# A change to a kernel

A Trainium2 kernel in raw Bass. Each change is traced through the code before it is run; then its result is given, and at the end why.

## The inputs

From the reference program:

~~~python
kernel_name = 'mk_gps_d2_gnn_r8_07d691'
~~~

The reference program's inputs, by name, type and shape:

~~~text
x: float32 [2000, 256]
src: int32 [64000]
dst: int32 [64000]
edge_attr_128: float32 [64000, 128]
edge_attr_16: float32 [64000, 16]
edge_attr_4: float32 [64000, 4]
edge_weight: float32 [64000]
L0_gnn_w1: float32 [256, 64]
L0_gnn_b1: float32 [64]
L0_gnn_kw1: float32 [128, 32]
L0_gnn_kb1: float32 [32]
L0_gnn_kw2: float32 [32, 4160]
L0_gnn_kb2: float32 [4160]
L0_gnn_w2: float32 [64, 256]
L0_gnn_b2: float32 [256]
L0_gnn_g_in: float32 [256]
L0_gnn_be_in: float32 [256]
L0_gnn_m_in: float32 [256]
L0_gnn_v_in: float32 [256]
L0_gnn_g_msg: float32 [64]
L0_gnn_be_msg: float32 [64]
L0_gnn_m_msg: float32 [64]
L0_gnn_v_msg: float32 [64]
L0_gnn_g_upd: float32 [64]
L0_gnn_be_upd: float32 [64]
L0_gnn_m_upd: float32 [64]
L0_gnn_v_upd: float32 [64]
L0_gnn_g_out: float32 [256]
L0_gnn_be_out: float32 [256]
L0_gnn_m_out: float32 [256]
L0_gnn_v_out: float32 [256]
L0_mix_w_qkv: float32 [256, 768]
L0_mix_b_qkv: float32 [768]
L0_mix_kln_g: float32 [32]
L0_mix_kln_b: float32 [32]
L0_mix_vln_g: float32 [32]
L0_mix_vln_b: float32 [32]
L0_mix_w1: float32 [256, 256]
L0_mix_b1: float32 [256]
L0_mix_w2: float32 [256, 256]
L0_mix_b2: float32 [256]
L0_ffn_weight: float32 [256, 256]
L0_ffn_bias: float32 [256]
L1_gnn_W_up0: float32 [64, 64]
L1_gnn_W_up1: float32 [64, 64]
L1_gnn_M1: float32 [16, 64]
L1_gnn_M2: float32 [64, 64]
L1_gnn_M3: float32 [64, 64]
L1_gnn_M4: float32 [64, 256]
L1_gnn_W_lin0: float32 [64, 64]
L1_gnn_W_lin1: float32 [64, 64]
L1_gnn_Wsc0: float32 [64, 64]
L1_gnn_Wsc1: float32 [64, 64]
L1_gnn_Wc0: float32 [64, 5]
L1_gnn_Wc1: float32 [64, 4]
L1_gnn_WB0: float32 [64, 64]
L1_gnn_WB1: float32 [64, 64]
L1_gnn_gamma0: float32 [64]
L1_gnn_beta0: float32 [64]
L1_gnn_gamma1: float32 [64]
L1_mix_Wqkv: float32 [1536, 256]
L1_mix_Wout: float32 [256, 512]
L1_mix_bout: float32 [256]
L1_ffn_attention_mask: float32 [8, 1, 1, 512]
L1_ffn_wr: float32 [256, 1]
L1_ffn_br: float32 [1]
L1_ffn_w1: float32 [256, 1024]
L1_ffn_b1: float32 [1024]
L1_ffn_w2: float32 [1024, 256]
L1_ffn_b2: float32 [256]
~~~

## The kernel

This version passes the check below. Parts that the changes do not touch are left out, as marked.

~~~python
from contextlib import ExitStack
import concourse.bass as bass
from concourse import mybir
F32 = mybir.dt.float32
I32 = mybir.dt.int32
F32R = mybir.dt.float32r
BF16 = mybir.dt.bfloat16
ALU = mybir.AluOpType
ACT = mybir.ActivationFunctionType
AX = mybir.AxisListType
P = 128
N, D, E = 2000, 256, 64000
NT = (N + P - 1) // P
NPAD = NT * P
# ... lines 15 to 18 left out
H = 64
# ... lines 20 to 25 left out
CH = H + 1 + KH
# ... lines 27 to 38 left out
RBS = ROUNDS + 1
OCT = 8 * P
NSLOT = 3
TQ = 6
# ... lines 43 to 50 stand in the diff
SEL = N // 2 - 1
class Area:
    def __init__(self, tensor, start, end):
        self.tensor, self.at, self.end = tensor, start, end
    def take(self, n):
        a = self.at
        self.at += n
        assert self.at <= self.end, (self.at, self.end)
        return self.tensor[:, a:a + n]
def build(nc, A, out):
    ctx = ExitStack()
    with ctx:
        def sb(name, cols, dt=F32, parts=P):
            return ctx.enter_context(nc.sbuf_tensor(name, [parts, cols], dt))
        def sem(name):
            return ctx.enter_context(nc.semaphore(name))
        arena = sb("arena", ARENA)
        ring = sb("ring", RING)
        XT = sb("XT", 2 * NPAD)[:, :].rearrange("p (k n) -> p k n", k=2)
# ... lines 70 to 81 left out
        ps = ctx.enter_context(nc.psum_tensor("ps", [P, 8, 512], F32))
        sm = Area(small, 0, SMALL)
        ident = sm.take(P)
        iota8 = sm.take(WIN)
        st = sm.take(NT * 6).rearrange("p (t s) -> p t s", s=6)
        mv = sm.take(NT * 2).rearrange("p (t s) -> p t s", s=2)
        var = sm.take(NT)
        std = sm.take(NT)
        rs = sm.take(NT)
# ... lines 91 to 94 left out
        ones = sm.take(P)
# ... lines 96 to 105 left out
        boc = sm.take(2)
        bvec = sm.take(2)
        l1v = sm.take(6).rearrange("p (v c) -> p v c", v=3)
        mvo = sm.take(4).rearrange("p (k s) -> p k s", k=2)
        sto = sm.take(2 * 4 * 6).rearrange("p (k c s) -> p k c s", k=2, c=4)
        ss = sm.take(2)
        nrm = sm.take(2)
        osc = sm.take(2)
        obi = sm.take(2)
        brc = sm.take(1)
        fb1 = sm.take(8)
        wcol = sm.take(NT)
        cnt3 = sm.take(3 * NT).rearrange("p (c t) -> p c t", c=3)
        mw = sm.take(NT)
# ... lines 120 to 125 stand in the diff
            return arena[:, off:off + k * NPAD].rearrange("p (k n) -> p k n", k=k)
        YT = cols(0)
        ROW = rows(4096)
        YROW = rows(8192)
        LT = cols(12288)
        H1T = LT
        MO = cols(4096)
        MT = arena[0:H, 16384:16384 + NPAD]
        EA = arena[:, 8192:9728].rearrange("p (g e) -> p g e", g=3)
        KC = arena[:, 9728:11264].rearrange("p (b g c) -> p b g c", b=3, c=32)
# ... lines 136 to 152 left out
        AFT = r0.take(2 * 160).rearrange("p (b e) -> p b e", b=2)
# ... lines 154 to 185 left out
        acc1 = arena[:, 4096:4096 + NA * NPAD].rearrange("p (h n) -> p h n", h=NA)
        a3 = Area(arena, 4096 + NA * NPAD, 23552)
        G1 = a3.take(NSLOT * 4 * D).rearrange("p (g s c) -> p g s c", g=NSLOT, s=4)
        Q = a3.take(2 * 4 * 8 * H).rearrange("p (g s c) -> p g s c", g=2, s=4)
        EV = a3.take(2 * 9 * H).rearrange("p (g b c) -> p g b c", g=2, c=H)
        SS = a3.take(3 * 8 * 32).rearrange("p (o s k w) -> p o s k w", o=3, s=8, k=4)
        OH = a3.take(8 * WIN).rearrange("p (s w) -> p s w", s=8)
        a3b = Area(arena, 26752, 29824)
        R1 = a3b.take(OCT // 2)
        R2 = a3b.take(OCT // 2)
        R3 = a3b.take(OCT // 2)
# ... lines 197 to 214 stand in the diff
        fb2 = r4.take(256)
        fw1 = ring[:, 0:2048].rearrange("p (k c) -> p k c", k=2)
        fw2 = r4.take(2048).rearrange("p (m c) -> p m c", m=8)
        OUTR = XT.rearrange("p k n -> p (k n)").rearrange("p (t d) -> p t d", d=D)
        junk = XT[:, 0, 0:N]
        mtab = nc.dram_tensor("mtab", [NPAD, H], F32, kind="Internal").ap()
        utab = nc.dram_tensor("utab", [NPAD, D], F32, kind="Internal").ap()
        lod = nc.dram_tensor("lod", [ET], F32, kind="Internal").ap()
        S = {n: sem(n) for n in (
            "s_zero", "s_idx", "s_const", "s_x", "s_w0", "s_lod", "s_lo", "s_npass", "s_dve", "s_span",
            "s_bnvar", "s_bnstd", "s_bn", "s_lt", "s_msg", "s_mt", "s_mtr", "s_mrow", "s_mtab",
            "s_wc", "s_kv", "s_kvc", "s_mx", "s_vstd", "s_kvt", "s_kvm", "s_A", "s_Am",
            "s_G", "s_Gm", "s_bv", "s_bvm", "s_h1", "s_h1e", "s_mm", "s_moe", "s_mo",
            "s_e", "s_relu", "s_tr", "s_rc", "s_mask", "s_seg", "s_oc", "s_aff", "s_ae", "s_con", "s_conc",
            "s_rmw", "s_step", "s_base",
            "s_u", "s_ue", "s_o0", "s_w1", "s_ff", "s_up", "s_upr", "s_utab", "s_w4", "s_fw1",
# ... lines 231 to 239 stand in the diff
        rbl = [sem(f"rbl{k}") for k in range(3)]
        g1l = [sem(f"g1l{k}") for k in range(NSLOT)]
        block = ctx.enter_context(nc.Block())
        NLOAD = {}
        def fills(n, of, slots):
            return len(range(n % slots, of, slots))
        turned = ps[:, 5, 0:32 * NA]
        pick = ident.rearrange("p (t k w) -> p k t w", t=4, k=4)
        def sums(t):
            return turned.rearrange("p (h w) -> p h w", h=NA)[:, :, WIN * t:WIN * t + WIN]
# ... lines 250 to 255 left out
        def _(sp):
# ... lines 257 to 286 left out
            sp.dma_start(LO[:, :], lod.rearrange("(a n) -> a n", a=1).broadcast_to([P, ET])).then_inc(S["s_lo"], 16)
# ... lines 288 to 290 left out
            sp.wait_ge(colT[0], 8)
# ... lines 292 to 298 left out
            sp.wait_ge(S["s_ue"], 4)
            for d_, n_ in ((wkv1.rearrange("p k c -> p (k c)"), "wkv1"), (wq1.rearrange("p k c -> p (k c)"), "wq1"),
                           (woT.rearrange("p k c -> p (k c)"), "woT"), (bu.rearrange("p k c -> p (k c)"), "bu"),
# ... lines 302 to 309 stand in the diff
            sp.dma_start(shv.rearrange("p t k -> p (t k)"), A["sh"]).then_inc(S["s_utab"], 16)
            sp.wait_ge(S["s_upr"], 8)
            sp.dma_start(utab.rearrange("(t p) h -> p t h", p=P), UPR).then_inc(S["s_utab"], 16)
# ... lines 313 to 333 left out
        def _(pool):
# ... lines 335 to 345 left out
            with pool.Fori(0, npass) as j:
                for n in range(NQ):
                    pool.wait_ge(S["s_prod"], j * NQ + n + 1)
                    pool.sem_inc(S["s_step"], 1)
                    for k in range(4):
# ... lines 351 to 354 left out
                        else:
                            pool.dma_start(G1[0:1, n % NSLOT, k, 0:H], mtab[0:1, :]).then_inc(g1l[n % NSLOT], 16)
        @block.scalar
        def _(act):
            def rows_and_std(v):
                if v:
                    for i in range(NT // 2):
                        act.wait_ge(rowT[v], i + 1)
                        act.activation(ROW[:, 2 * i:2 * i + 2, :].rearrange("p t d -> p (t d)"),
                                       ps[:, 4 + i % 4, :], ACT.Copy).then_inc(row[v], 1)
                act.wait_ge(lnvar[v], 1)
                act.activation(std, var, ACT.Sqrt).then_inc(lnstd[v], 1)
            def cols_out(v):
                for i in range(NT // 2):
                    c, k = divmod(i, 2)
                    act.wait_ge(colT[v], i + 1)
                    act.activation(YT[:, k, 512 * c:512 * c + 512], ps[:, i % 4, :], ACT.Copy).then_inc(col[v], 1)
            act.wait_ge(S["s_bnvar"], 1)
            act.activation(bns, bnt, ACT.Sqrt).then_inc(S["s_bnstd"], 1)
            rows_and_std(0)
            cols_out(0)
            act.wait_ge(col[0], 8)
            act.wait_ge(S["s_bn"], 1)
            for k in range(2):
                act.activation(LT[:, k, :], YT[:, k, :], ACT.Relu, bias=bnb[:, k:k + 1],
                               scale=bns[:, k:k + 1]).then_inc(S["s_lt"], 1)
            for c in range(4):
                act.wait_ge(S["s_msg"], c + 1)
                act.activation(MT[:, 512 * c:512 * c + 512], ps[0:H, c, :], ACT.Relu, bias=bnb[0:H, 2:3],
                               scale=bns[0:H, 2:3]).then_inc(S["s_mt"], 1)
# ... lines 385 to 389 left out
            act.wait_ge(S["s_w0"], 16 * NLOAD["s_w0"])
            npass = vload(act)
            def relu(j, n):
                act.wait_ge(S["s_e"], j * QT + n + 2)
                act.wait_ge(S["s_tr"], j * QT + max(n - 2, -1) + 2)
                act.activation(RT[:, n % 2, :], ps[:, 0, 0:P], ACT.Relu, bias=kb1c[:, 0:1]).then_inc(S["s_relu"], 1)
            def edges(j, n):
                act.wait_ge(S["s_tr"], j * QT + n + 2)
                act.wait_ge(S["s_seg"], j * QT + max(n - 4, -1) + 2)
                act.activation(MR[:, n % 4, :, H + 1:], ps[:, 1, 0:P].rearrange("p (t q) -> p t q", t=4),
                               ACT.Copy).then_inc(S["s_rc"], 1)
            def affine(j, n):
                act.wait_ge(S["s_aff"], j * XT_ + n + 2)
                ins = None
                if n < QT:
                    ins = act.activation(AF[:, n % 2, :], ps[:, 4, 0:CH], ACT.Copy)
                if n >= 2:
# ... lines 407 to 409 left out
                    ins = act.activation(AFT[0:CH, b % 2, 32 * k:32 * k + 32].rearrange("p (t w) -> p t w", t=4),
# ... lines 411 to 424 left out
            def mix(j, n):
# ... lines 426 to 437 left out
                if n in H1AT:
# ... lines 439 to 443 left out
                    act.activation(H1T[:, o, 512 * c:512 * c + 512], ps[:, 6 + i % 2, :], ACT.Gelu,
                                   bias=bvec[:, o:o + 1]).then_inc(S["s_h1e"], 1)
                if n in MOAT:
# ... lines 447 to 449 left out
                    act.activation(MO[:, o, 512 * c:512 * c + 512], ps[:, 6 + i % 2, :], ACT.Identity,
                                   bias=b2c[:, o:o + 1]).then_inc(S["s_moe"], 1)
# ... lines 452 to 464 left out
            for c in range(4):
                act.wait_ge(S["s_u"], c + 1)
                act.activation(U[half_of(c), NCH * c:NCH * (c + 1)], ps[half_of(c), c, 0:NCH], ACT.Relu,
                               bias=bnb[half_of(c), 3:4], scale=bns[half_of(c), 3:4]).then_inc(S["s_ue"], 1)
# ... lines 469 to 472 left out
            for i in range(NT // 2):
                act.wait_ge(S["s_up"], i + 1)
                act.activation(UPR[:, 2 * i:2 * i + 2, :].rearrange("p t d -> p (t d)"), ps[:, 4 + i % 4, :],
                               ACT.Copy).then_inc(S["s_upr"], 1)
# ... lines 477 to 480 left out
            def collect(j, n, par):
# ... lines 482 to 486 left out
                act.activation(EV[:, par, 5:8:2, :], sg[:, 4:5, :].broadcast_to([P, 2, H]), ACT.Copy).then_inc(S["s_ev"], 1)
# ... lines 488 to 492 left out
            def mix1(j, n):
# ... lines 494 to 503 left out
                if t < NT and f == 4:
                    act.wait_ge(S["s_vnf"], c + 1)
                    act.activation(VS1[:, 0, :], VS1[:, 0, :], ACT.Sqrt).then_inc(S["s_v1std"], 1)
                if t < NT and f == 5:
                    act.wait_ge(S["s_rk1"], c + 1)
                    act.wait_ge(S["s_kvt1"], c + 1)
                    for h in range(8):
                        v = act.activation(VN1[:, 64 * h:64 * h + 64], ps[:, 6, 64 * h:64 * h + 64], ACT.Identity,
                                           scale=VS1[:, 0, h:h + 1])
# ... lines 513 to 519 left out
                if n == HEAD + 4:
                    act.wait_ge(S["s_G1"], j + 1)
                    act.activation(GM1.rearrange("p g c -> p (g c)"), ps[:, 6, :], ACT.Copy).then_inc(S["s_Gm1"], 1)
            act.memzero(acc1[:, 3:NA, :]).then_inc(S["s_acc1"], 1)
            act.sem_inc(S["s_ev"], 2)
            act.sem_inc(S["s_v1n"], 1)
            with act.Fori(0, npass) as j:
# ... lines 527 to 529 left out
                for o in range(NO):
                    silu(j, o + 1, 1)
                    collect(j, 2 * o, 0)
                    mix1(j, 2 * o)
                    silu(j, o + 1, 2)
# ... lines 535 to 569 stand in the diff
                pe.wait_ge(xtd[v], 1)
                for i in range(NT // 2):
                    if v == 3:
                        pe.wait_ge(xtd[v], i // 2 + 1)
                    if i >= 4:
                        pe.wait_ge(row[v], i - 3)
                    for t in range(2):
                        for k in range(2):
                            tr = pe.transpose(ps[:, 4 + i % 4, t * D + k * P:t * D + (k + 1) * P],
                                              XT[:, k, (2 * i + t) * P:(2 * i + t + 1) * P], ident)
                    tr.then_inc(rowT[v], 1)
            def to_cols(v):
                for i in range(NT // 2):
                    c, k = divmod(i, 2)
                    pe.wait_ge(lny[v], 4 * c + 4)
                    if i >= 4:
                        pe.wait_ge(col[v], i - 3)
                    for t in range(4):
                        tr = pe.transpose(ps[:, i % 4, t * P:(t + 1) * P], YROW[:, 4 * c + t, k * P:(k + 1) * P], ident)
                    tr.then_inc(colT[v], 1)
            pe.wait_ge(S["s_const"], 16 * NLOAD["s_const"])
            pe.wait_ge(S["s_idx"], 32)
            pe.wait_ge(S["s_span"], 1)
            pe.transpose(ps[0:1, 7, 0:125], span[0:125, 0:1], ident[0:125, 0:125]).then_inc(S["s_span"], 1)
# ... lines 594 to 600 left out
            for i in range(2):
                pe.wait_ge(S["s_mt"], 2 * i + 2)
                for t in range(8):
                    n = 8 * i + t
                    tr = pe.transpose(ps[:, 4 + i, t * H:(t + 1) * H], MT[:, n * P:(n + 1) * P], ident[0:H, 0:H])
                tr.then_inc(S["s_mtr"], 1)
            pe.wait_ge(S["s_w0"], 16 * NLOAD["s_w0"])
# ... lines 608 to 621 left out
            def edge_rows(j, n):
# ... lines 623 to 625 left out
                pe.transpose(ps[:, 1, 0:P], RT[:, n % 2, :], ident).then_inc(S["s_tr"], 1)
            def affine(j, n, part):
                if part == 0:
                    pe.wait_ge(S["s_ae"], j * XT_ + n + 1)
                    if n >= 2:
                        tr = pe.transpose(ps[0:CH, 4, P:2 * P], AF[:, n % 2, :], ident)
                        if n >= QT:
                            tr.then_inc(S["s_aff"], 1)
# ... lines 634 to 779 left out
            def layer(j, o, layer_, par=0, rbn=0, after=True):
# ... lines 781 to 788 left out
                for h in range(2):
                    for g in range(2):
                        hs = slice(h * H, h * H + k)
# ... lines 792 to 794 left out
            def weights(j, n, quad, octet):
# ... lines 796 to 798 left out
                for a in range(2):
                    c = (2 * quad + a) * P
                    for h in range(2):
                        hs = slice(h * H, (h + 1) * H)
# ... lines 803 to 812 left out
            def turn(j, n, par):
                pe.wait_ge(S["s_ev"], j * NQ + n + 3)
                pe.wait_ge(S["s_rmw1"], j * 4 * (NQ + 2) + 4 * (n + 2) + 1)
                for m, (b, k) in enumerate(((7, 3), (5, 2), (4, 1), (0, 0), (2, 0))):
                    tr = pe.matmul(turned[:, 32 * m:32 * m + 32], EV[:, par, b:b + 2, :].rearrange("p b c -> p (b c)"),
                                   pick[:, k, :, :], start=True, stop=True)
                tr.then_inc(S["s_turn"], 1)
            def mix1(j, n):
# ... lines 821 to 831 left out
                if 1 <= t <= NT and f == 1:
                    pe.wait_ge(S["s_v1n"], c + 1)
                    r = P if t < NT else LAST
                    for g in range(4):
                        mm = pe.matmul(ps[:, 7, g * P:(g + 1) * P], VN1[0:r, g * P:(g + 1) * P],
                                       K1[(t - 1) % 2][0:r, g * P:(g + 1) * P], start=(t == 1 and g == 0), stop=(t == NT),
                                       skip_group_check=True)
# ... lines 839 to 863 left out
            with pe.Fori(0, npass) as j:
# ... lines 865 to 881 left out
                turn(j, NQ - 1, 1)
                pe.wait_ge(S["s_silu"], (j + 1) * MLPS)
                for k in range(3):
# ... lines 885 to 946 stand in the diff
                if t >= 4:
                    pe.wait_ge(S["s_out"], t - 3)
                for m in range(8):
                    mm = pe.matmul(ps[:, 4 + t % 4, 0:D], HT[:, m, t * P:(t + 1) * P], fw2[:, m, :],
# ... lines 951 to 953 left out
        def _(dve):
            links = [0]
            def link(ins):
                links[0] += 1
                ins.then_inc(S["s_dve"], 1)
                dve.wait_ge(S["s_dve"], links[0])
            def layer_norm(v):
                for t in range(NT):
                    if v:
                        dve.wait_ge(row[v], t // 2 + 1)
                    ins = dve.bn_stats(st[:, t, :], ROW[:, t, :])
                link(ins)
                for t in range(NT):
                    ins = dve.bn_aggr(mv[:, t, :], st[:, t, :])
                link(ins)
                dve.tensor_scalar(var, mv[:, :, 1], EPS, None, ALU.add).then_inc(lnvar[v], 1)
                dve.wait_ge(lnstd[v], 1)
                link(dve.reciprocal(rs, std))
                for t in range(NT):
                    dve.tensor_scalar(YROW[:, t, :], ROW[:, t, :], mv[:, t, 0:1], rs[:, t:t + 1],
                                      ALU.subtract, ALU.mult).then_inc(lny[v], 1)
            dve.memset(ROW[:, NT - 1, :], 0.0).then_inc(S["s_zero"], 1)
            dve.memset(XT[:, :, N:NPAD], 0.0).then_inc(S["s_zero"], 1)
# ... lines 977 to 994 left out
            dve.wait_ge(S["s_const"], 16 * NLOAD["s_const"])
            dve.tensor_scalar(bnt, bnv[:, 3, :], EPS, None, ALU.add).then_inc(S["s_bnvar"], 1)
# ... lines 997 to 1014 left out
            dve.wait_ge(S["s_w0"], 16 * NLOAD["s_w0"])
# ... lines 1016 to 1115 left out
            for i in range(8):
                c, o = divmod(i, 2)
                dve.wait_ge(S["s_mo"], i + 1)
                xc = XT[:, o, NCH * c:NCH * (c + 1)]
# ... lines 1120 to 1124 left out
            for i in range(8):
                c, o = divmod(i, 2)
                dve.wait_ge(S["s_mo"], 8 + i + 1)
                xc = XT[:, o, 512 * c:512 * c + 512]
                ins = dve.scalar_tensor_tensor(xc, ps[:, 4 + i % 4, :], bfc[:, o:o + 1], xc, ALU.add, ALU.add)
# ... lines 1130 to 1133 left out
            dve.wait_ge(S["s_w1"], 16 * NLOAD["s_w1"])
# ... lines 1135 to 1138 left out
            dve.wait_ge(colT[2], 8)
            dve.memset(acc1[:, 0:3, :], 0.0).then_inc(S["s_acc1"], 1)
# ... lines 1141 to 1147 left out
            with dve.Fori(0, npass) as j:
# ... lines 1149 to 1153 left out
                def select(t0, o, slot, step):
# ... lines 1155 to 1159 left out
                    else:
                        dve.wait_ge(S["s_oh"], c + 1)
                        dve.tensor_tensor(SS[:, slot, :, :, :], OH.unsqueeze(2).broadcast_to([P, 8, 4, WIN]),
                                          shv[:, bass.ds(t0, 8), :].unsqueeze(3).broadcast_to([P, 8, 4, WIN]),
                                          ALU.mult).then_inc(S["s_oh"], 1)
# ... lines 1165 to 1182 left out
                def mix1(n):
                    t, f = divmod(n, TQ)
                    c = j * NT + t
                    if t < NT and f == 4:
                        dve.wait_ge(S["s_v1q"], c + 1)
                        vs = VS1.rearrange("p u h -> p (u h)")
                        dve.tensor_scalar(vs, vs, 1.0 / 64, EPS, ALU.mult, ALU.add).then_inc(S["s_v1s"], 1)
                        dve.wait_ge(S["s_v1s"], c + 1)
                        dve.tensor_tensor(VS1[:, 0, :], VS1[:, 0, :], VS1[:, 1, :], ALU.mult).then_inc(S["s_vnf"], 1)
                    if t < NT and f == 5:
                        dve.wait_ge(S["s_v1std"], c + 1)
                        dve.reciprocal(VS1[:, 0, :], VS1[:, 0, :]).then_inc(S["s_rk1"], 1)
                    if n == HEAD:
                        dve.wait_ge(S["s_kvt1"], (j + 1) * NT + 1)
                        dve.tensor_tensor(KVM1, ps[:, 7, :].rearrange("p (g c) -> p g c", g=4),
                                          mask64.unsqueeze(1).broadcast_to([P, 4, P]), ALU.mult).then_inc(S["s_kvm1"], 1)
                    if n - 1 in Y1AT:
# ... lines 1200 to 1202 left out
                        xc = XT[:, o, 512 * c:512 * c + 512]
                        dve.scalar_tensor_tensor(xc, ps[:, 6 + i % 2, :], once, xc, ALU.mult, ALU.add).then_inc(S["s_y1e"], 1)
                for n in range(NQ):
# ... lines 1206 to 1209 left out
                    for part in range(3):
                        ins = products(n % 2, n % NSLOT, part)
                    ins.then_inc(S["s_prod"], 1)
# ... lines 1213 to 1218 left out
                    first = window_starts(4 * n, 4)
                    for t in range(4):
                        add1(n, t, first)
                dve.memset(once, 0.0)
# ... lines 1223 to 1298 stand in the diff
                                ps[:, 4 + i, :].rearrange("p (t c) -> p t c", c=P)[:, :, 0]).then_inc(S["s_wcol"], 1)
            dve.wait_ge(S["s_wcol"], 4)
            link(dve.memset(cnt3[:, 0, 0:1], 0.0))
            for t in range(NT):
                w = wcol[:, t:t + 1]
                if t:
                    link(dve.tensor_scalar(junk[:, 0:t * P], WB[:, 0:t * P], w, 0.0, ALU.is_ge, ALU.add,
                                           accum_out=cnt3[:, 0, t:t + 1]))
                link(dve.tensor_scalar(junk[:, t * P:N], WB[:, t * P:N], w, 0.0, ALU.is_gt, ALU.add,
# ... lines 1308 to 1314 left out
            for t in range(NT):
# ... lines 1316 to 1319 left out
                dve.tensor_tensor(o, o, YROW[:, t, :], ALU.add).then_inc(S["s_out"], 1)
def kernel(**inputs):
# ... lines 1322 to 1324 left out
    I = {k: np.asarray(v) for k, v in inputs.items()}
# ... lines 1326 to 1333 left out
    def blocks(parts):
        a = np.zeros((128, 2, 128), np.float32)
        for n, b in enumerate(parts):
            r = 64 * (n % 2)
            a[r:r + 64, n // 2, r:r + 64] = b
        return a.reshape(128, 256)
    A = {}
# ... lines 1341 to 1359 left out
    pat = np.zeros((2, 128, 2, 128), np.float32)
# ... lines 1361 to 1389 left out
    A["wkv"] = kt(np.concatenate([wq[:, :, 1].reshape(D, D), wq[:, :, 2].reshape(D, D)], 1))
    A["bkvr"] = np.concatenate([bq[:, 1].reshape(-1), bq[:, 2].reshape(-1)])[None]
    A["gkv"] = np.tile(np.concatenate([np.tile(m("kln_g"), 8), np.tile(m("vln_g"), 8)]), (128, 1))
    A["bkv"] = np.tile(np.concatenate([np.tile(m("kln_b"), 8), np.tile(m("vln_b"), 8)]), (128, 1))
# ... lines 1394 to 1396 left out
    A["b1c"] = colv(m("b1"))
    A["b2c"] = colv(m("b2")[perm])
    A["wfT"] = kt(np.ascontiguousarray(I["L0_ffn_weight"].T[perm][:, perm]))
# ... lines 1400 to 1406 stand in the diff
        a[:w.shape[0], :64] = w
        a[64:64 + w.shape[0], :64] = w
        return a
    A["m1"], A["m2"], A["m3"] = two(g1("M1")), two(g1("M2")), two(g1("M3"))
    A["m4"] = np.tile(g1("M4"), (2, 1))
    wl = np.zeros((2, 64, NA, 4, 64), np.float32)
    w0, w1 = g1("W_lin0"), g1("W_lin1")
    for half, h, c in ((0, 0, 3), (0, 1, 2), (1, 2, 1), (1, 3, 1), (0, 4, 2), (1, 4, 3)):
        wl[half, :, h, c] = w1
# ... lines 1416 to 1422 stand in the diff
    A["l1v"] = np.concatenate([colv(gam), colv(bet), colv(is0)], 1)
    Wqkv = I["L1_mix_Wqkv"][:, perm]
    A["wq1"] = kt(Wqkv[0:512])
    A["wkv1"] = kt(np.ascontiguousarray(Wqkv[512:].T))
    A["woT"] = kt(np.ascontiguousarray(I["L1_mix_Wout"][perm].T))
    A["boc"] = colv(I["L1_mix_bout"][perm])
    f = lambda n: I["L1_ffn_" + n]
    A["wr"] = colv(f("wr")[perm, 0])
# ... lines 1431 to 1448 left out
~~~

## The check

Each version is built for the chip and then run in the instruction-level simulator with its race detector on. The run must end, and the outputs must be finite and agree with the reference within bounds. A version can fail by a data race, a semaphore race, a deadlock, NaN or inf, wrong values, a read of memory that it has not written, or a refusal by the build. The simulator fills memory that was never written with NaN and refuses most reads of bytes that still belong to an earlier tile.

## Change 1, to the kernel above

~~~diff
--- before.py
+++ after.py
@@ -43,8 +43,9 @@
 HEAD = TQ * NT + 2
 Y1AT = [HEAD + 6 + 2 * i for i in range(8)]
 NCH = 500
+SLOTS = ((0, 3, 0), (1, 2, 0), (4, 2, 3), (2, 0, 1), (3, 0, 1))
 EPS = 1e-5
-SMALL = 1720
+SMALL = 1736
 NA = 5
 ARENA = 32256
 RING = 7744
@@ -120,6 +121,10 @@
         wr = sm.take(2)
         wmean = sm.take(32)
         once = sm.take(1)
+        vm = sm.take(2)
+        mean0 = sm.take(2)
+        bb = sm.take(2)
+        nb = sm.take(8)
         def rows(off):
             return arena[:, off:off + NT * D].rearrange("p (t d) -> p t d", d=D)
         def cols(off, k=2):
@@ -197,18 +202,17 @@
         RBF = a3b.take(3 * OCT // 2).rearrange("p (g e) -> p g e", g=3)
         r3 = Area(ring, 0, 2432)
         shv = r3.take(ETP * 4).rearrange("p (t k) -> p t k", k=4)
-        AR = arena[:, 18432:22528].rearrange("p (t b c) -> p t b c", b=4, c=64)
-        BR = arena[:, 26752:30848].rearrange("p (t b c) -> p t b c", b=4, c=64)
-        TMP = [arena[:, 22528 + 512 * i:23040 + 512 * i].rearrange("p (t c) -> p t c", c=64) for i in range(4)]
-        BT = cols(12320)
-        OT = cols(18432)
+        T4 = arena[:, 14336:18336].rearrange("p (u c n) -> p u c n", u=2, c=4)
+        PQ = arena[:, 18432:20432].rearrange("p (u v n) -> p u v n", u=2, v=2)
+        BC = arena[:, 20480:24480].rearrange("p (u c n) -> p u c n", u=2, c=4)
+        OT = cols(26752)
         HT = cols(12320, 8)
         WB = arena[:, 28704:28704 + NPAD]
         r4 = Area(ring, 2432, 6720)
         wl = vacc[:, 0:NA * D].rearrange("p (h c) -> p h c", h=NA)
-        bdb = r4.take(256).rearrange("p (k c) -> p k c", k=2)
+        wbq = r4.take(128).rearrange("p (k c) -> p k c", k=2)
         bds = r4.take(256).rearrange("p (k c) -> p k c", k=2)
-        wc = r4.take(9 * 64).rearrange("p (v c) -> p v c", v=9)
+        wc = r4.take(9)
         pat = r4.take(512).rearrange("p (a b c) -> p a b c", a=2, b=2)
         wrb = r4.take(256).rearrange("p (k c) -> p k c", k=2)
         ltm = r4.take(P)
@@ -231,9 +235,10 @@
             "s_k1", "s_k1q", "s_v1", "s_v1q", "s_v1s", "s_v1std", "s_rk1", "s_v1n", "s_kvt1", "s_vnf",
             "s_kvm1", "s_A1", "s_Am1", "s_G1", "s_Gm1",
             "s_y1", "s_y1e", "s_acc1", "s_mlp", "s_silu", "s_tpw", "s_prod", "s_seg1", "s_ev", "s_turn", "s_rmw1", "s_oh",
-            "s_ar", "s_are", "s_b", "s_bt", "s_bte", "s_o", "s_oe", "s_nr", "s_nre", "s_nvar", "s_nstd",
+            "s_z", "s_zz", "s_sq", "s_zf", "s_b", "s_o", "s_oe", "s_nr", "s_nre", "s_nvar", "s_nstd", "s_obi", "s_ot", "s_nb",
             "s_wb", "s_wbe", "s_wct", "s_wcol", "s_hh", "s_he", "s_yy", "s_out", "s_store", "s_base1")}
-        lnr = [[sem(f"{w}{n}") for n in range(4)] for w in ("rowT", "row", "lnvar", "lnstd", "lny", "colT", "col", "xt")]
+        lnr = [[sem(f"{w}{n}") if n or w not in ("rowT", "row", "xt") else None for n in range(4)]
+               for w in ("rowT", "row", "lnvar", "lnstd", "lny", "colT", "col", "xt")]
         rowT, row, lnvar, lnstd, lny, colT, col, xtd = lnr
         gath = [sem(f"gath{k}") for k in range(4)]
         eal = [sem(f"eal{k}") for k in range(3)]
@@ -302,8 +307,8 @@
                            (m1, "m1"), (m2, "m2"), (m3, "m3"), (m4, "m4"), (mask64, "mask64")):
                 ld(d_, A[n_], "s_w1")
             sp.wait_ge(S["s_o0"], 8)
-            for d_, n_ in ((wl.rearrange("p k c -> p (k c)"), "wl"), (bdb.rearrange("p k c -> p (k c)"), "bdb"),
-                           (bds.rearrange("p k c -> p (k c)"), "bds"), (wc.rearrange("p k c -> p (k c)"), "wc"),
+            for d_, n_ in ((wl.rearrange("p k c -> p (k c)"), "wl"), (wbq.rearrange("p k c -> p (k c)"), "wbq"),
+                           (bds.rearrange("p k c -> p (k c)"), "bds"), (wc, "wc"),
                            (pat.rearrange("p a b c -> p (a b c)"), "pat"), (ltm, "ltm"), (fb2, "fb2"),
                            (fw2.rearrange("p m c -> p (m c)"), "fw2")):
                 ld(d_, A[n_], "s_w4")
@@ -535,35 +540,75 @@
                     silu(j, o + 2, 0)
                     collect(j, 2 * o + 1, 1)
                     mix1(j, 2 * o + 1)
-            for i in range(NT // 2):
-                act.wait_ge(S["s_ar"], i + 1)
-                act.activation(AR[:, 2 * i:2 * i + 2, :, :].rearrange("p t b c -> p (t b c)"), ps[:, 4 + i % 4, :],
-                               ACT.Copy).then_inc(S["s_are"], 1)
-            def back(i):
-                c, k = divmod(i, 2)
-                act.wait_ge(S["s_bt"], i + 1)
-                act.activation(BT[:, k, 512 * c:512 * c + 512], ps[:, i % 4, :], ACT.Copy).then_inc(S["s_bte"], 1)
-            for i in range(4):
-                back(i)
-            for i in range(4, 8):
-                back(i)
-            for i in range(8):
-                c, k = divmod(i, 2)
-                act.wait_ge(S["s_o"], i + 1)
-                act.activation(OT[:, k, 512 * c:512 * c + 512], ps[:, 4 + i % 4, :], ACT.Copy).then_inc(S["s_oe"], 1)
+            act.activation(std, ones[:, 0:NT], ACT.Sqrt)
+            act.wait_ge(S["s_w4"], 16 * NLOAD["s_w4"])
+            for u in range(2):
+                act.wait_ge(S["s_z"], 2 * u + 1)
+                act.activation(T4[:, u, 2:4, :], ps[:, 4 * u + 2:4 * u + 4, 0:NCH], ACT.Square).then_inc(S["s_sq"], 1)
+                act.wait_ge(S["s_z"], 2 * u + 2)
+                act.activation(T4[:, u, 0:2, :], ps[:, 4 * u:4 * u + 2, 0:NCH], ACT.Square).then_inc(S["s_sq"], 1)
+                for v in range(2):
+                    act.activation(PQ[:, u, v, :], ps[:, 4 * u, 0:NCH], ACT.Identity, bias=wc[:, 5 * v:5 * v + 1],
+                                   scale=wc[:, 5 * v + 1:5 * v + 2]).then_inc(S["s_sq"], 1)
+            for u in range(2):
+                for k in (1, 0):
+                    act.wait_ge(S["s_o"], 2 * u + 2 - k)
+                    act.activation(OT[:, k, 2 * NCH * u:2 * NCH * (u + 1)].rearrange("p (a n) -> p a n", a=2),
+                                   ps[:, 4 * u + 2 * k:4 * u + 2 * k + 2, 0:NCH], ACT.Copy).then_inc(S["s_oe"], 1)
             act.wait_ge(S["s_nvar"], 1)
             act.activation(nrm, nrm, ACT.Sqrt).then_inc(S["s_nstd"], 1)
-            rows_and_std(3)
-            cols_out(3)
+            act.wait_ge(S["s_obi"], 1)
+            for c in range(4):
+                oc = OT[:, 0, 512 * c:512 * c + 512]
+                act.activation(oc, oc, ACT.Identity, bias=obi[:, 0:1], scale=osc[:, 0:1]).then_inc(xtd[3], 1)
+            def rows_out(i):
+                act.wait_ge(rowT[3], i + 1)
+                act.activation(ROW[:, 2 * i:2 * i + 2, :].rearrange("p t d -> p (t d)"), ps[:, (i + 4) % 8, :],
+                               ACT.Copy).then_inc(row[3], 1)
+            def std_of(g):
+                act.wait_ge(lnvar[3], g + 1)
+                act.activation(std[:, 4 * g:4 * g + 4], var[:, 4 * g:4 * g + 4], ACT.Sqrt).then_inc(lnstd[3], 1)
+            def normalised(g):
+                act.wait_ge(S["s_nb"], g + 1)
+                for t in range(4 * g, 4 * g + 4):
+                    act.activation(YROW[:, t, :], ROW[:, t, :], ACT.Identity, bias=nb[:, t:t + 1],
+                                   scale=rs[:, t:t + 1]).then_inc(lny[3], 1)
+            def col_out(c):
+                for k in range(2):
+                    act.wait_ge(colT[3], 2 * c + k + 1)
+                    act.activation(YT[:, k, 512 * c:512 * c + 512], ps[:, 4 + 2 * (c % 2) + k, :],
+                                   ACT.Copy).then_inc(col[3], 1)
+            def hidden(i):
+                c, m = divmod(i, 8)
+                act.wait_ge(S["s_hh"], i + 1)
+                act.activation(HT[:, m, 512 * c:512 * c + 512], ps[:, i % 4, :], ACT.Gelu_apprx_tanh,
+                               bias=fb1[:, m:m + 1]).then_inc(S["s_he"], 1)
+            for i in range(4):
+                rows_out(i)
+            std_of(0)
+            rows_out(4)
+            rows_out(5)
+            normalised(0)
+            rows_out(6)
+            rows_out(7)
+            std_of(1)
+            col_out(0)
+            normalised(1)
+            std_of(2)
+            std_of(3)
+            for i in range(4):
+                hidden(i)
+            col_out(1)
+            for i in range(4, 8):
+                hidden(i)
+            col_out(2)
+            col_out(3)
             for c in range(4):
                 act.wait_ge(S["s_wb"], c + 1)
                 act.activation(WB[:, 512 * c:512 * c + 512], ps[:, 4 + c, :], ACT.Identity,
                                bias=brc[:, 0:1]).then_inc(S["s_wbe"], 1)
-            for i in range(32):
-                c, m = divmod(i, 8)
-                act.wait_ge(S["s_hh"], i + 1)
-                act.activation(HT[:, m, 512 * c:512 * c + 512], ps[:, i % 4, :], ACT.Gelu_apprx_tanh,
-                               bias=fb1[:, m:m + 1]).then_inc(S["s_he"], 1)
+            for i in range(8, 32):
+                hidden(i)
         @block.tensor
         def _(pe):
             def to_rows(v):
@@ -885,62 +930,115 @@
                     pe.wait_ge(rbl[k], (j + 1) * RBS * 32)
             pe.wait_ge(S["s_base1"], 1)
             pe.wait_ge(S["s_w4"], 16 * NLOAD["s_w4"])
-            for i in range(NT // 2):
-                if i >= 4:
-                    pe.wait_ge(S["s_are"], i - 3)
+            for u in range(2):
+                begun = []
+                for n, (h, c0, c1) in enumerate(SLOTS):
+                    if n in (2, 3):
+                        pe.wait_ge(S["s_zz"], 2 * u + n - 1)
+                    for a in range(2):
+                        for r, c in ((0, c0), (1, c1)):
+                            hs = slice(r * H, (r + 1) * H)
+                            mm = pe.matmul(ps[a * H:(a + 1) * H, 4 * u + c, 0:NCH], wl[hs, h, c * H:(c + 1) * H],
+                                           acc1[hs, h, (2 * u + a) * NCH:(2 * u + a + 1) * NCH],
+                                           start=((a, c) not in begun), stop=(n in (2, 4)), skip_group_check=True)
+                            begun.append((a, c))
+                    if n in (0, 1):
+                        mm.then_inc(S["s_zz"], 1)
+                    if n in (2, 4):
+                        mm.then_inc(S["s_z"], 1)
+            for u in range(2):
+                pe.wait_ge(S["s_zf"], u + 1)
+                for k in (1, 0):
+                    for a in range(2):
+                        pe.matmul(ps[:, 4 * u + 2 * k + a, 0:NCH], bds[:, k, :],
+                                  YT[:, k, (2 * u + a) * NCH:(2 * u + a + 1) * NCH], start=True, stop=False,
+                                  skip_group_check=True)
+                for k in (1, 0):
+                    if k == 0:
+                        pe.wait_ge(S["s_b"], u + 1)
+                    for c in (2 * k, 2 * k + 1):
+                        for a in range(2):
+                            mm = pe.matmul(ps[c % 2 * H:(c % 2 + 1) * H, 4 * u + 2 * k + a, 0:NCH],
+                                           wbq[a * H:(a + 1) * H, min(c, 1), :], BC[a * H:(a + 1) * H, u, c, :],
+                                           start=False, stop=True, skip_group_check=True)
+                    mm.then_inc(S["s_o"], 1)
+            def rows_x(i):
                 for t in range(2):
-                    for h in range(NA):
-                        mm = pe.matmul(ps[:, 4 + i % 4, t * D:(t + 1) * D], acc1[:, h, (2 * i + t) * P:(2 * i + t + 1) * P],
-                                       wl[:, h, :], start=(h == 0), stop=(h == NA - 1))
-                mm.then_inc(S["s_ar"], 1)
-            def back(i):
-                c, k = divmod(i, 2)
-                pe.wait_ge(S["s_b"], c // 2 + 1)
-                if i >= 4:
-                    pe.wait_ge(S["s_bte"], i - 3)
-                for t in range(4):
-                    tr = pe.transpose(ps[:, i % 4, t * P:(t + 1) * P],
-                                      BR[:, 4 * c + t, 2 * k:2 * k + 2, :].rearrange("p b c -> p (b c)"), ident)
-                tr.then_inc(S["s_bt"], 1)
-            for i in range(4):
-                back(i)
-            for i in range(4, 8):
-                back(i)
-            for i in range(8):
-                c, k = divmod(i, 2)
-                pe.wait_ge(S["s_bte"], i + 1)
-                pe.wait_ge(S["s_oe"], i - 3) if i >= 4 else pe.wait_ge(S["s_are"], 8)
-                pe.matmul(ps[:, 4 + i % 4, :], bdb[:, k, :], BT[:, k, 512 * c:512 * c + 512], start=True, stop=False)
-                pe.matmul(ps[:, 4 + i % 4, :], bds[:, k, :], YT[:, k, 512 * c:512 * c + 512], start=False,
-                          stop=True).then_inc(S["s_o"], 1)
-            pe.wait_ge(S["s_nr"], 1)
-            for o in range(2):
+                    for k in range(2):
+                        pe.matmul(ps[:, (i + 4) % 8, t * D + k * P:t * D + (k + 1) * P],
+                                  XT[:, k, (2 * i + t) * P:(2 * i + t + 1) * P], ident, start=(t == 0 and k == 0),
+                                  stop=False, skip_group_check=True)
+            def rows_o(i):
+                pe.wait_ge(xtd[3], i // 2 + 1)
+                pe.wait_ge(S["s_ot"], i // 2 + 1)
+                for t in range(2):
+                    for k in range(2):
+                        mm = pe.matmul(ps[:, (i + 4) % 8, t * D + k * P:t * D + (k + 1) * P],
+                                       OT[:, k, (2 * i + t) * P:(2 * i + t + 1) * P], ident, start=False, stop=True,
+                                       skip_group_check=True)
+                mm.then_inc(rowT[3], 1)
+            def col_turn(c):
+                pe.wait_ge(lny[3], 4 * c + 4)
                 for k in range(2):
-                    mm = pe.matmul(ps[:, 0, o:o + 1], pat[:, k, o, :], ss[:, k:k + 1], start=(k == 0), stop=(k == 1))
-            mm.then_inc(S["s_nre"], 1)
-            to_rows(3)
-            to_cols(3)
-            pe.wait_ge(row[3], 8)
-            pe.wait_ge(S["s_fw1"], 16)
-            for c in range(4):
-                pe.wait_ge(col[3], 2 * c + 2)
-                for k in range(2):
-                    mm = pe.matmul(ps[:, 4 + c, :], wrb[:, k, :], YT[:, k, 512 * c:512 * c + 512],
-                                   start=(k == 0), stop=(k == 1))
-                mm.then_inc(S["s_wb"], 1)
-            for i in range(4):
-                pe.wait_ge(S["s_wbe"], 4)
-                for t in range(4):
-                    tr = pe.transpose(ps[:, 4 + i, t * P:(t + 1) * P], WB[:, (4 * i + t) * P:(4 * i + t + 1) * P], ident)
-                tr.then_inc(S["s_wct"], 1)
-            for i in range(32):
+                    if c >= 2:
+                        pe.wait_ge(col[3], 2 * c - 3 + k)
+                    for t in range(4):
+                        tr = pe.transpose(ps[:, 4 + 2 * (c % 2) + k, t * P:(t + 1) * P],
+                                          YROW[:, 4 * c + t, k * P:(k + 1) * P], ident)
+                    tr.then_inc(colT[3], 1)
+            def hidden(i):
                 c, m = divmod(i, 8)
+                if m == 0:
+                    pe.wait_ge(col[3], 2 * c + 2)
                 if i >= 4:
                     pe.wait_ge(S["s_he"], i - 3)
                 for k in range(2):
                     mm = pe.matmul(ps[:, i % 4, :], fw1[:, k, m * P:(m + 1) * P], YT[:, k, 512 * c:512 * c + 512],
                                    start=(k == 0), stop=(k == 1))
                 mm.then_inc(S["s_hh"], 1)
+            pe.wait_ge(S["s_oe"], 2)
+            rows_x(4)
+            rows_x(5)
+            pe.wait_ge(S["s_nr"], 1)
+            pe.wait_ge(S["s_oe"], 4)
+            for o in range(2):
+                for k in range(2):
+                    mm = pe.matmul(ps[:, 7, o:o + 1], pat[:, k, o, :], ss[:, k:k + 1], start=(k == 0), stop=(k == 1))
+            mm.then_inc(S["s_nre"], 1)
+            rows_x(6)
+            rows_x(7)
+            for i in range(3):
+                rows_x(i)
+            pe.wait_ge(S["s_nvar"], 1)
+            rows_x(3)
+            for i in range(NT // 2):
+                rows_o(i)
+            col_turn(0)
+            pe.wait_ge(S["s_fw1"], 16)
+            pe.wait_ge(row[3], 8)
+            for i in range(4):
+                hidden(i)
+            col_turn(1)
+            for i in range(4, 8):
+                hidden(i)
+            col_turn(2)
+            col_turn(3)
+            for c in range(4):
+                pe.wait_ge(col[3], 2 * c + 2)
+                pe.wait_ge(col[3], 6 if c < 2 else 8)
+                for k in range(2):
+                    mm = pe.matmul(ps[:, 4 + c, :], wrb[:, k, :], YT[:, k, 512 * c:512 * c + 512],
+                                   start=(k == 0), stop=(k == 1))
+                mm.then_inc(S["s_wb"], 1)
+            for i in range(8, 12):
+                hidden(i)
+            for i in range(4):
+                pe.wait_ge(S["s_wbe"], 4)
+                for t in range(4):
+                    tr = pe.transpose(ps[:, 4 + i, t * P:(t + 1) * P], WB[:, (4 * i + t) * P:(4 * i + t + 1) * P], ident)
+                tr.then_inc(S["s_wct"], 1)
+            for i in range(12, 32):
+                hidden(i)
             pe.wait_ge(S["s_wcol"], 4)
             for t in range(NT):
                 pe.wait_ge(S["s_he"], 8 * (t // 4) + 8)
@@ -1223,76 +1321,86 @@
                 next_windows(b0 + j * per + per)
             dve.drain().then_inc(S["s_base1"], 1)
             dve.wait_ge(S["s_w4"], 16 * NLOAD["s_w4"])
-            t0, t1, t2, t3 = TMP
-            def W(v):
-                return wc[:, v, :].unsqueeze(1).broadcast_to([P, NT // 2, 64])
-            def tt(o, a, b, op):
-                link(dve.tensor_tensor(o, a, b, op))
-            for h in range(2):
-                A_ = AR[:, h * NT // 2:(h + 1) * NT // 2, :, :]
-                B_ = BR[:, h * NT // 2:(h + 1) * NT // 2, :, :]
-                A0 = A_[:, :, 0, :]
-                dve.wait_ge(S["s_are"], 4 * h + 4)
-                tt(t0, A_[:, :, 1, :], A_[:, :, 1, :], ALU.mult)
-                tt(t1, A_[:, :, 2, :], A_[:, :, 2, :], ALU.mult)
-                tt(t0, t0, t1, ALU.add)
-                tt(t1, A_[:, :, 3, :], A_[:, :, 3, :], ALU.mult)
-                tt(t0, t0, t1, ALU.add)
-                tt(t1, A0, A0, ALU.mult)
-                tt(t2, A0, W(1), ALU.mult)
-                tt(t2, t2, W(0), ALU.add)
-                tt(t3, t1, W(3), ALU.mult)
-                tt(t2, t2, t3, ALU.add)
-                tt(t3, t0, W(4), ALU.mult)
-                tt(t2, t2, t3, ALU.add)
-                tt(t2, t2, A0, ALU.mult)
-                tt(t3, t0, W(2), ALU.mult)
-                tt(B_[:, :, 0, :], t2, t3, ALU.add)
-                tt(t2, A0, W(6), ALU.mult)
-                tt(t2, t2, W(5), ALU.add)
-                tt(t3, t1, W(7), ALU.mult)
-                tt(t2, t2, t3, ALU.add)
-                tt(t3, t0, W(8), ALU.mult)
-                tt(t2, t2, t3, ALU.add)
-                for x in range(3):
-                    ins = dve.tensor_tensor(B_[:, :, 1 + x, :], A_[:, :, 1 + x, :], t2, ALU.mult)
-                ins.then_inc(S["s_b"], 1)
-            dve.wait_ge(S["s_oe"], 8)
-            for k in range(2):
-                for c in range(4):
-                    ins = dve.bn_stats(sto[:, k, c, :], OT[:, k, c * NCH:(c + 1) * NCH])
+            dve.tensor_copy(wrb, wr.unsqueeze(2).broadcast_to([P, 2, P]))
+            dve.tensor_tensor(bb, l1v[:, 1, :], boc, ALU.add)
+            def mark(ins):
+                links[0] += 1
+                ins.then_inc(S["s_dve"], 1)
+                return links[0]
+            for u in range(2):
+                aa, s1, s2, s3 = (T4[:, u, c, :] for c in range(4))
+                p, g = PQ[:, u, 0, :], PQ[:, u, 1, :]
+                dve.wait_ge(S["s_sq"], 4 * u + 1)
+                link(dve.tensor_tensor(s2, s2, s3, ALU.add))
+                dve.wait_ge(S["s_sq"], 4 * u + 2)
+                sum_done = mark(dve.tensor_tensor(s1, s1, s2, ALU.add))
+                dve.wait_ge(S["s_sq"], 4 * u + 3)
+                p_done = mark(dve.scalar_tensor_tensor(p, aa, wc[:, 3:4], p, ALU.mult, ALU.add))
+                dve.wait_ge(S["s_sq"], 4 * u + 4)
+                g_done = mark(dve.scalar_tensor_tensor(g, aa, wc[:, 7:8], g, ALU.mult, ALU.add))
+                dve.wait_ge(S["s_dve"], max(sum_done, p_done))
+                p_done = mark(dve.scalar_tensor_tensor(p, s1, wc[:, 4:5], p, ALU.mult, ALU.add))
+                dve.wait_ge(S["s_dve"], g_done)
+                g_done = mark(dve.scalar_tensor_tensor(g, s1, wc[:, 8:9], g, ALU.mult, ALU.add))
+                dve.wait_ge(S["s_dve"], p_done)
+                p_done = mark(dve.tensor_tensor(p, p, ps[:, 4 * u, 0:NCH], ALU.mult))
+                dve.wait_ge(S["s_dve"], g_done)
+                dve.tensor_tensor(BC[:, u, 1:4, :], ps[:, 4 * u + 1:4 * u + 4, 0:NCH],
+                                  g.unsqueeze(1).broadcast_to([P, 3, NCH]), ALU.mult).then_inc(S["s_zf"], 1)
+                dve.wait_ge(S["s_dve"], p_done)
+                dve.scalar_tensor_tensor(BC[:, u, 0, :], s1, wc[:, 2:3], p, ALU.mult, ALU.add).then_inc(S["s_b"], 1)
+            dve.memset(OT[:, :, N:NPAD], 0.0)
+            for u in range(2):
+                for k in (1, 0):
+                    dve.wait_ge(S["s_oe"], 2 * u + 2 - k)
+                    for c in (2 * u, 2 * u + 1):
+                        ins = dve.bn_stats(sto[:, k, c, :], OT[:, k, c * NCH:(c + 1) * NCH])
             link(ins)
             for k in range(2):
                 ins = dve.bn_aggr(mvo[:, k, :], sto[:, k, :, :].rearrange("p c s -> p (c s)"))
             link(ins)
             link(dve.tensor_tensor(ss, mvo[:, :, 0], mvo[:, :, 0], ALU.mult))
             dve.tensor_tensor(ss, ss, mvo[:, :, 1], ALU.add).then_inc(S["s_nr"], 1)
+            link(dve.tensor_tensor(vm, mvo[:, :, 1], l1v[:, 2, :], ALU.mult))
+            dve.tensor_tensor(mean0, mvo[:, :, 0], l1v[:, 2, :], ALU.mult)
+            link(dve.tensor_scalar(vm, vm, EPS, None, ALU.add))
             dve.wait_ge(S["s_nre"], 1)
-            link(dve.tensor_copy(nrm, ps[:, 0, 0:2]))
-            link(dve.tensor_copy(nrm[0:H, 0:1], mvo[0:H, 0, 1:2]))
-            dve.tensor_scalar(nrm, nrm, EPS, None, ALU.add).then_inc(S["s_nvar"], 1)
+            dve.tensor_tensor(nrm, ps[:, 7, 0:2], vm, ALU.add).then_inc(S["s_nvar"], 1)
             dve.wait_ge(S["s_nstd"], 1)
             link(dve.reciprocal(osc, nrm))
             link(dve.tensor_tensor(osc, osc, l1v[:, 0, :], ALU.mult))
-            link(dve.tensor_tensor(obi, mvo[:, :, 0], osc, ALU.mult))
-            link(dve.tensor_tensor(obi, obi, l1v[:, 2, :], ALU.mult))
-            link(dve.tensor_tensor(obi, l1v[:, 1, :], obi, ALU.subtract))
-            link(dve.tensor_tensor(obi, obi, boc, ALU.add))
-            dve.tensor_copy(wrb, wr.unsqueeze(2).broadcast_to([P, 2, P]))
+            link(dve.tensor_tensor(obi, mean0, osc, ALU.mult))
+            dve.tensor_tensor(obi, bb, obi, ALU.subtract).then_inc(S["s_obi"], 1)
+            dve.wait_ge(S["s_obi"], 1)
+            dve.wait_ge(S["s_oe"], 4)
             for c in range(4):
-                for k in range(2):
-                    xc = XT[:, k, 512 * c:512 * c + 512]
-                    ins = dve.scalar_tensor_tensor(xc, OT[:, k, 512 * c:512 * c + 512], osc[:, k:k + 1], xc, ALU.mult,
-                                                   ALU.add)
-                links[0] += 1
-                ins.then_inc(S["s_dve"], 1)
-            for c in range(4):
-                dve.wait_ge(S["s_dve"], links[0] - 3 + c)
-                for k in range(2):
-                    xc = XT[:, k, 512 * c:512 * c + 512]
-                    ins = dve.tensor_scalar(xc, xc, obi[:, k:k + 1], None, ALU.add)
-                ins.then_inc(xtd[3], 1)
-            layer_norm(3)
+                oc = OT[:, 1, 512 * c:512 * c + 512]
+                dve.tensor_scalar(oc, oc, osc[:, 1:2], obi[:, 1:2], ALU.mult, ALU.add).then_inc(S["s_ot"], 1)
+            def scales(g):
+                dve.wait_ge(lnstd[3], g + 1)
+                link(dve.reciprocal(rs[:, 4 * g:4 * g + 4], std[:, 4 * g:4 * g + 4]))
+                if g < 2:
+                    dve.scalar_tensor_tensor(nb[:, 4 * g:4 * g + 4], mv[:, 4 * g:4 * g + 4, 0], -1.0,
+                                             rs[:, 4 * g:4 * g + 4], ALU.mult, ALU.mult).then_inc(S["s_nb"], 1)
+            for g in range(4):
+                for i in range(2 * g, 2 * g + 2):
+                    dve.wait_ge(row[3], i + 1)
+                    for t in range(2 * i, 2 * i + 2):
+                        ins = dve.bn_stats(st[:, t, :], ROW[:, t, :])
+                    if g and i == 2 * g:
+                        scales(g - 1)
+                link(ins)
+                for t in range(4 * g, 4 * g + 4):
+                    ins = dve.bn_aggr(mv[:, t, :], st[:, t, :])
+                link(ins)
+                dve.tensor_scalar(var[:, 4 * g:4 * g + 4], mv[:, 4 * g:4 * g + 4, 1], EPS, None,
+                                  ALU.add).then_inc(lnvar[3], 1)
+            scales(3)
+            for t in range(8, NT):
+                if t == 8:
+                    dve.wait_ge(lny[3], 8)
+                dve.tensor_scalar(YROW[:, t, :], ROW[:, t, :], mv[:, t, 0:1], rs[:, t:t + 1],
+                                  ALU.subtract, ALU.mult).then_inc(lny[3], 1)
             for i in range(4):
                 dve.wait_ge(S["s_wct"], i + 1)
                 dve.tensor_copy(wcol[:, 4 * i:4 * i + 4],
@@ -1400,7 +1508,7 @@
     A["bfc"] = colv(I["L0_ffn_bias"][perm])
     g1 = lambda n: I["L1_gnn_" + n]
     A["bu"] = blocks([g1("W_up0")] + [g1("W_up1")] * 3)
-    A["bdb"] = blocks([g1("WB0")] + [g1("WB1")] * 3)
+    A["wbq"] = np.tile(np.concatenate([g1("WB0"), g1("WB1")], 1), (2, 1))
     A["bds"] = blocks([g1("Wsc0")] + [g1("Wsc1")] * 3)
     def two(w):
         a = np.zeros((128, 128), np.float32)
@@ -1416,7 +1524,7 @@
     for half, h in ((1, 0), (1, 1), (0, 2), (0, 3)):
         wl[half, :, h, 0] = w0
     A["wl"] = wl.reshape(128, NA * D)
-    A["wc"] = np.tile(np.concatenate([g1("Wc0").T.reshape(-1), g1("Wc1").T.reshape(-1)]), (128, 1))
+    A["wc"] = np.tile(np.concatenate([g1("Wc0"), g1("Wc1")], 1), (2, 1))
     gam = np.concatenate([g1("gamma0")] + [g1("gamma1")] * 3)
     bet = np.concatenate([g1("beta0"), np.zeros(192, np.float32)])
     is0 = np.concatenate([np.ones(64, np.float32), np.zeros(192, np.float32)])
~~~

### Trace

1. Diff in order.
- Constants: `SLOTS`; SMALL 1720→1736; `vm`, `mean0`, `bb`, `nb` added.
- Arena views: AR/BR/TMP/BT become T4, PQ, BC; OT moves to 26752. Ring: `wbq` replaces `bdb`, and `wc` shrinks to 9 columns.
- Semaphores: s_ar, s_are, s_bt, s_bte leave; s_z, s_zz, s_sq, s_zf, s_obi, s_ot, s_nb enter; index 0 of rowT/row/xt becomes None.
- SP loads: `wbq`, flat `wc`.
- ACT: squares, PQ, OT copies, affine of OT k=0, a reordered tail.
- PE: 64×64-tiled down projection, bds+wbq groups, rows by identity matmul, a reordered tail.
- DVE: new polynomial, norm and grouped layer norm. Host: `wbq`, `wc`.

2. Space. New small columns are 2+2+2+8 = 14, and the limit grows by 16. T4 is 2·4·500 = 4000 (14336:18336), PQ 2000, BC 4000 (20480:24480), OT 26752..30848, inside ARENA 32256. The ring area shrinks. Semaphores: +7−4−3 = 0. Index 0 of `row` is guarded by `if v` in both printed users.

3. Down projection, u=0. Slot 0 writes bank 3 from row tile 0 and bank 0 from row tile 64. Slot 1 writes 2 and 0. Slot 2 writes 2 and 3; bank 3 changes row tile. Does a different row tile collide there? The Trainium skill's PSUM page says different row tiles must not write one bank × quadrant at once. `pe.wait_ge(S["s_zz"], 1)` precedes slot 2, and the increment sits on slot 0's last matmul; matmuls complete in program order. Slot 3 moves bank 0 to row tile 0, after s_zz ≥ 2, which is slot 1. Slot 4 keeps the row tiles. For u=1 the values are 3 and 4.

4. Flags. `(a, c) not in begun` gives start once per bank and 64-partition half, so the bits clear on quadrants 2a, 2a+1 only. Banks 2, 3 finish at slot 2, banks 0, 1 at slot 4, as s_z counts. The pairs match the host fill: h=0 (c3, c0), h=1 (c2, c0), h=4 (c2, c3), h=2,3 (c0, c1).

5. Are banks 0..3 free now, earlier than the old `back`? PE has passed `s_silu >= (j+1)*MLPS` in the loop and then s_base1, which DVE raises on a drain. Banks 4..7 were written at this same point before the change.

6. Is T4 free? It covers G1 (14336:17408) and the start of Q. DVE reads G1 and is drained. Pool's `else` branch also writes G1 by DMA; whether its last fills are waited for before s_base1 stands in left-out lines. The old tail wrote HT over the same bytes, but later. This stays an open risk that no printed line turns into a fault.

7. ACT and DVE values. s_sq rises 4 per u. DVE forms s2+s3 after 4u+1, s1 after 4u+2, p after +3, g after +4. p = W0+W1·A0+W3·A0²+W4·s, times A0, plus W2·s; g = W5+W6·A0+W7·A0²+W8·s. Both equal the old formulas, with `wc` now per partition, tiled twice. Every DVE read-after-write has an s_dve wait: `max(sum_done, p_done)`, g_done, p_done. `link` and `mark` share one counter. Each op has at most one PSUM tensor input.

8. PE reuse. bds with start=True writes banks 4u+2, +3, then 4u, 4u+1, all after s_zf ≥ u+1. Does DVE still read bank 4u? `p * ps[:, 4*u]` precedes the BC op on DVE's FIFO; the last op reads only s1 and p. ACT's PQ reads lie behind s_sq 4u+4, which DVE has awaited.

9. wbq groups. Bank 4u+2k+a takes only row tile a, and the column half is c%2. The full-height bds matmul before it occupies the same rows, so it is not a separate disjoint row tile. start=False adds onto set bits. BC rows a·64 hold node chunk 2u+a, matching the YT slice. BC component 0 waits for s_b; components 2, 3 were finished at s_zf. s_o is 1, 2, 3, 4 for (u,k) = (0,1), (0,0), (1,1), (1,0), and ACT waits 2u+2−k.

10. OT. ACT fills 1000 columns per (u,k); DVE zeroes 2000:2048. The RBF bytes under that pad were last read by PE in the loop, before s_z. ACT's affine chunk 3 reads the pad after s_obi, a later DVE increment. bn_stats takes 500 columns after s_oe.

11. Norm. nrm = ps + var·is0 + EPS, where the old code overwrote block 0 instead of adding. Is ps zero on that block? `pat` starts as zeros and its fill is left out, so this stays unproved, with no printed contradiction. obi = beta + boc − mean·is0·osc, the old sum. pat uses bank 7 after s_oe ≥ 4; rows_x(3), also bank 7, waits for s_nvar, which follows DVE's read.

12. Rows. Bank (i+4)%8: rows_x(4), (5) use banks 0, 1 after s_oe ≥ 2; 6, 7, 0, 1, 2 come after s_oe ≥ 4. Only the first matmul has start=True; the other regions meet clear bits and overwrite, then rows_o adds OT after xtd[3] and s_ot ≥ i//2+1. XT is no longer updated. The printed later uses of its bytes are scratch (`junk`) and output (OUTR).

13. Deadlock, tail. Rows 0–3 → lnvar 1 needs row 2; std_of(0) → scales(0) after row 3 → s_nb 1 → normalised(0) → lny 4 → col_turn(0). std_of(1) needs lnvar 2, available after row 4. scales(1) gives s_nb 2, freeing normalised(1) after col_out(0). std_of(2) needs lnvar 3, which needs rows 5, 6 and lnstd 2. scales(2) precedes lnvar 4, and std_of(2) precedes std_of(3). DVE's t=8 waits for lny 8, so the two incrementers of lny are ordered. No cycle.

14. Banks and hidden. col_turn(0) uses 4, 5 after lny 4, and ACT read both rows before that. c=1 uses 6, 7 likewise; c=2 waits col 1, 2; c=3 waits 3, 4. hidden uses banks 0–3 after row[3] ≥ 8. wb waits 6 for banks 4, 5 and 8 for banks 6, 7. hidden(8..11) needs s_he 5..8, all raised before ACT's WB block; hidden(12) needs 9, after it.

15. Overlaps. HT m=7 (26656:28704) and WB (28704:30752) overlap OT. ACT writes them after PE's hidden or wb matmuls, which follow row[3] ≥ 8, hence all rows_o reads. YT is overwritten after colT[3], behind the bds reads. HT over T4/PQ/BC comes after all their consumers.

16. Weighing. Nothing printed fails. The riskiest new access is the row-tile change in banks 3 and 0, closed by the s_zz waits. The unseen remainder is G1's last DMA fills under T4 and the zeros of `pat`. The forecast is a pass.

Verdict before the run: it passes the check (chance of passing: 78 in 100).

### Result

The version passed the check.

## Why change 1 passed

A near version failed with a data race:

~~~text
PsumBankConflict: PSUM bank conflict (core 0): DVE READ(ps) and the earlier Activation READ(ps) both use PSUM bank 2, partitions 0-31, and nothing orders them: the earlier instruction is Activation instruction #1777 and engine DVE is only synchronized with Activation instructions through #1776.
Prior Instruction I-9876 : ACT Activation wait:S[s_o]>=1 out=[dt.float32@arena_set+28800:[[32256, 128], [1, 1000]]] in=[dt.float32@ps_set+1024:[[4096, 128], [512, 2], [1, 500]], 0, 1, 0] func=ActivationFunctionType.Copy  update:S[s_oe]++1
Current Instruction I-36245 : DVE BNStats wait:S[s_o]>=1 out=[dt.float32@small_set+1079:[[1736, 128], [1, 6]]] in=[dt.float32@ps_set+1024:[[4096, 128], [1, 500]]] 
~~~

From that version to this one:

~~~diff
--- before.py
+++ after.py
@@ -236,5 +236,5 @@
             "s_kvm1", "s_A1", "s_Am1", "s_G1", "s_Gm1",
             "s_y1", "s_y1e", "s_acc1", "s_mlp", "s_silu", "s_tpw", "s_prod", "s_seg1", "s_ev", "s_turn", "s_rmw1", "s_oh",
-            "s_z", "s_zz", "s_sq", "s_zf", "s_b", "s_o", "s_oe", "s_st", "s_nr", "s_nre", "s_nvar", "s_nstd", "s_obi", "s_ot", "s_nb",
+            "s_z", "s_zz", "s_sq", "s_zf", "s_b", "s_o", "s_oe", "s_nr", "s_nre", "s_nvar", "s_nstd", "s_obi", "s_ot", "s_nb",
             "s_wb", "s_wbe", "s_wct", "s_wcol", "s_hh", "s_he", "s_yy", "s_out", "s_store", "s_base1")}
         lnr = [[sem(f"{w}{n}") if n or w not in ("rowT", "row", "xt") else None for n in range(4)]
@@ -998,5 +998,4 @@
                 mm.then_inc(S["s_hh"], 1)
             pe.wait_ge(S["s_oe"], 2)
-            pe.wait_ge(S["s_st"], 1)
             rows_x(4)
             rows_x(5)
@@ -1354,9 +1353,8 @@
             for u in range(2):
                 for k in (1, 0):
-                    dve.wait_ge(S["s_o"], 2 * u + 2 - k)
-                    for a in range(2):
-                        ins = dve.bn_stats(sto[:, k, 2 * u + a, :], ps[:, 4 * u + 2 * k + a, 0:NCH])
-                ins.then_inc(S["s_st"], 1)
-            dve.wait_ge(S["s_st"], 2)
+                    dve.wait_ge(S["s_oe"], 2 * u + 2 - k)
+                    for c in (2 * u, 2 * u + 1):
+                        ins = dve.bn_stats(sto[:, k, c, :], OT[:, k, c * NCH:(c + 1) * NCH])
+            link(ins)
             for k in range(2):
                 ins = dve.bn_aggr(mvo[:, k, :], sto[:, k, :, :].rearrange("p c s -> p (c s)"))
~~~

The place most exposed was the statistics of the projection output. ACT copies banks `4*u+2*k` and the next to OT once `s_o` rises, and DVE also needs those values.

In the near version DVE waited on `s_o` too and ran `bn_stats` straight from `ps`. The message names the pair. I-9876, ACT Activation, reads from `ps_set+1024` (bank 2) and writes `arena+28800`, which is `OT[:, 1, ...]` (26752+2048). I-36245, DVE BNStats, reads bank 2. Both wait `S[s_o]>=1`, so nothing orders them.

The rule comes from the PSUM page and the message: two engines may not access one bank × 32-partition quadrant at once, reads against reads included.

Here `dve.wait_ge(S["s_oe"], 2 * u + 2 - k)` waits for ACT's copy, and `bn_stats` reads `OT` in SBUF. DVE no longer reads those banks for statistics, so PE needs only `pe.wait_ge(S["s_oe"], 2)` before `rows_x(4)`, and `s_st` goes. Elsewhere, DVE's reads of banks 4u to 4u+3 follow `s_sq` at 4u+4, after ACT's squares and PQ.

On a chip. No chip run of this version is shown, and a pass in the simulator leaves that open.

The trace in hindsight. Step 10 touches the deciding line, "bn_stats takes 500 columns after s_oe", but never asks about two engines reading one bank; step 8 asks only whether PE's writes to a bank come after DVE's and ACT's reads of it.

Step 2 is false: "guarded by `if v` in both printed users". `to_rows` also uses `row[v]`, and `xtd[v]` and `rowT[v]`, with no such guard; a call with 0 is not printed, and the build passing settles it.

Steps 6, 10 and 11 rested on left-out lines: G1's last fills, PE's last RBF reads and the fill of `pat`. The pass settles them for the simulator: no race was reported and the values agree within bounds.

To carry over. When a consumer's source moves between PSUM and an SBUF copy, check whether another engine reads the same bank × quadrant on the same producer semaphore; two reads need an order too.
